# A change to a kernel

A Trainium2 kernel in raw Bass. Each change is traced through the code before it is run; then its result is given, and at the end why.

## The inputs

The reference program's inputs, by name, type and shape:

~~~text
x: float32 [4, 512, 512]
fside_BxS2xS2_0: float32 [4, 512, 512]
ctx_1024: float32 [4, 512, 256]
L0_ffn_gate_w: float32 [8, 512]
L0_ffn_w1: float32 [8, 512, 2048]
L0_ffn_b1: float32 [8, 2048]
L0_ffn_w2: float32 [8, 2048, 512]
L0_ffn_b2: float32 [8, 512]
~~~

## The kernel

This version passes the check below. Parts that the changes do not touch are left out, as marked.

~~~python
from contextlib import ExitStack
import concourse.bass as bass
from concourse import mybir
ALU = mybir.AluOpType
ACT = mybir.ActivationFunctionType
F32 = mybir.dt.float32
F32R = mybir.dt.float32r
BF16 = mybir.dt.bfloat16
U32 = mybir.dt.uint32
AX = mybir.AxisListType
ds = bass.ds
P = 128
QEPS = 1e-06
QMAX = 127.0
LN_EPS = 1e-05
ROUND = 12582912.0
EULER = 2.718281828459045
def xattn_ffn(
    nc: bass.Bass,
    x: bass.AP,
    gate_up: bass.AP,
    ctx_w: bass.AP,
# ... lines 23 to 28 left out
):
    B, T, D = x.shape
    O = gate_up.shape[1]
    I = ctx_w.shape[2]
    E, _, DFF = w1.shape
    TOPK = 2
    TT = T // P
    KD = D // P
    KI = I // P
    OT = O // P
    H = KD // 2
    NT = B * TT
    FW = 2 * P
    EP = DFF // FW
    PAIRS = TOPK * EP
    NU = PAIRS * 2
    assert O == 2 * I and T == 512 and D == 512 and OT == TT == KD == 4
    x_v = x.rearrange("b (p j) d -> b p j d", j=TT)
    out_v = out.rearrange("b (p j) d -> b p j d", j=TT)
# ... lines 48 to 52 left out
    with ExitStack() as ctx:
        def sb(name, shape, dt=F32, stack=ctx):
            return stack.enter_context(nc.sbuf_tensor(name, shape, dt))
        def sem(name):
            return ctx.enter_context(nc.semaphore(name))
        def each(name):
            return [sem(f"{name}{b}") for b in range(B)]
        slot = [ctx.enter_context(nc.psum_tensor(f"slot{i}", [P, 2, 512], F32)) for i in range(4)]
        bank = [slot[i // 2][:, i % 2, :] for i in range(8)]
        SLOT_USES = (
            ("w.3.0 c.1 x.2.1 p1.0.1 wq1.1.0 x.3.1 a.0 r1.3 p1.2.1 s1.3 wq1.3.0 xq1.3.1 p1.3.0 wq2.1 c.3 a.3 xq2.2 "
# ... lines 64 to 70 left out
        )
        SLOTS = [uses.split() for uses in SLOT_USES]
        ALL_DRAINED = [len(uses) for uses in SLOTS]
        def place(use):
            for i, uses in enumerate(SLOTS):
                if use in uses:
                    return i, uses.index(use)
        res = sb("res", [P, NT, D])
        N_OP = 14
        B11H, B11L, B21H, B21L, B22H, B22L, T1H, T1L, T3H, T3L, T2H, T2L, T4L, T4H = range(N_OP)
        HI_AT = ((B11H, B21H), (T1L, B22H))
        LO_AT = ((B11L, B21L), (T3L, B22L))
        FULL_AT = ((T2H, T4H), (T1H, T3H))
        ident = sb("ident", [P, P])
        ones = sb("ones", [P, P])
        iota = sb("iota", [P, 2 * E])
        neg_half = sb("neg_half", [P, 4])
        half = sb("half", [P, 4])
        euler = sb("euler", [P, NT])
        gwt = sb("gwt", [P, KD, 2 * E], F32R)
        gwt_full = sb("gwt_full", [P, KD, E])
        tok_sum = sb("tok_sum", [P, KD, B])
        tok_total = sb("tok_total", [P, KD])
        sum_row = sb("sum_row", [P, E])
        top_v = sb("top_v", [P, 8])
        top_i = sb("top_i", [P, 8], U32)
        top_f = sb("top_f", [P, 8])
        onehot = sb("onehot", [P, TOPK, 2 * E])
        picked = sb("picked", [P, NT, 2 * E])
        lk = sb("lk", [P, TOPK, NT])
        lmin = sb("lmin", [P, NT])
        lmax = sb("lmax", [P, NT])
        lsub = sb("lsub", [P, NT])
        lpow = sb("lpow", [P, NT])
        is_top = sb("is_top", [P, TOPK, NT])
        lexp = sb("lexp", [P, TOPK, NT])
        lden = sb("lden", [P, NT])
        lrec = sb("lrec", [P, NT])
        rw = sb("rw", [P, PAIRS, NT])
        b1_rows = sb("b1_rows", [E * DFF // P, P])
        b1_all = sb("b1_all", [P, E * DFF // P])
        gelu_warm = sb("gelu_warm", [P, 1])
        b1_col = sb("b1_col", [P, NU])
        b1_now = sb("b1_now", [P, 2])
        early = ExitStack()
        def batch_sb(name, shape, dt=F32):
            return [sb(f"{name}{b}", shape, dt, early) for b in range(B)]
        xf = [sb(f"xf{tp}", [P, N_OP, H * T], F32, early) for tp in range(2)]
        def part(tp, i, n=1):
            return xf[tp][:, i:i + n, :].rearrange("p o t -> p (o t)")
        wv = batch_sb("wv", [P, OT, D])
        cv = batch_sb("cv", [P, OT, I])
        wsc_row = batch_sb("wsc_row", [P, O])
        stats = batch_sb("stats", [P, TT, 6])
        mv = batch_sb("mv", [P, TT, 2])
# ... lines 126 to 137 left out
        rscale = batch_sb("rscale", [P, 2, TT])
        gw_rows = wsc_row[0][0:E, :]
        XV_AT = ((B11H, 2), (B21H, 2), (B22H, 2), (T2L, 2))
        XQ_AT = (T2H, T1H, T3H, T2L)
        WQ_AT = (T4H, T1L, T3L, T4L)
# ... lines 143 to 148 left out
        def whole(tp, i):
            return xo[tp][:, i, :, :].rearrange("p k t -> p (k t)")
# ... lines 151 to 159 left out
        h_lo = sb("h_lo", [P, 4, T], F32R)
# ... lines 161 to 165 left out
        def block_a(f, h):
            return raw1[:, H * h:H * h + H, f * P:f * P + P]
        A11, A12, A21, A22 = block_a(0, 0), block_a(0, 1), block_a(1, 0), block_a(1, 1)
        S1, S2, S3, S4 = (ssum[:, i, :, :] for i in range(4))
        A_PLAIN = (A11, A12, A21, A22)
        A_OF = (A11, S2, A12, S3, S1, A22, S4)
        T_ORDER = (1, 3, 4, 5)
        B_OF = ((B11H, B11L), (T2H, T2L), (B21H, B21L), (T3H, T3L), (T1H, T1L), (T4H, T4L), (B22H, B22L))
# ... lines 174 to 194 left out
        top_ready = sem("top_ready")
        logcol_ps, lsub_ready, lexp_ready = sem("logcol_ps"), sem("lsub_ready"), sem("lexp_ready")
        raw1_load, raw2_load = sem("raw1_load"), sem("raw2_load")
        b1_load, b2_load = sem("b1_load"), sem("b2_load")
# ... lines 199 to 203 left out
        hid_ready, h_ready = sem("hid_ready"), sem("h_ready")
        y_ready, y_free = sem("y_ready"), sem("y_free")
        stored = sem("stored")
        x_bank, p_bank, w_bank, y_bank = bank[0], bank[1], bank[2], bank[4:8]
        TILES = ((0, 0), (1, 0), (1, 1), (0, 1))
        TILE_BANK = (x_bank, p_bank, w_bank, x_bank)
        b1_bank = bank[7][:, P:2 * P]
        block = ctx.enter_context(nc.Block())
        @block.sync
# ... lines 213 to 215 left out
            def load_x(b):
                sp.dma_start(res[:, b * TT:(b + 1) * TT, :], x_v[b]).then_inc(x_load[b], 16)
            def load_w(b):
                sp.dma_start(wv[b][:, :, :], wt_v[b]).then_inc(w_load[b], 16)
# ... lines 220 to 230 left out
            def value_of(k):
                return sp.value_load(top_i[0:1, k:k + 1], min_val=0, max_val=E - 1)
            expert = [value_of(0)]
            def load_w1(p):
                sp.dma_start(raw1[:, :, :], w1_v[ds(expert[p // EP], 1), p % EP].rearrange("e p k f -> (e p) k f")
                             ).then_inc(raw1_load, 16)
            def load_w2(p):
                sp.dma_start(raw2[:, :, :], w2_v[ds(expert[p // EP], 1), p % EP].rearrange("e f r d -> (e f) r d")
                             ).then_inc(raw2_load, 16)
# ... lines 240 to 262 left out
        def _(pool):
# ... lines 264 to 267 left out
            g.memset(neg_half[:, :], -0.5)
            g.memset(euler[:, :], EULER)
            g.iota(iota[:, :], pattern=[[0, 2], [1, E]], base=0, channel_multiplier=0,
                   allow_small_or_imprecise_dtypes=True)
            pool.wait_ge(pool_link, 1)
            g.affine_select(out=ident[:, :], in_=ident[:, :], compare_op=ALU.not_equal, fill=1.0, base=0,
                            pattern=[[-1, P]], channel_multiplier=1).then_inc(consts_ready, 1)
            def inv_std(b, c):
                pool.wait_ge(var_ready[b], c)
                g.tensor_tensor(rstd[c - 1][b][:, :], var_e[c - 1][b][:, :], neg_half[:, :], ALU.pow
                                ).then_inc(rstd_ready[b], 1)
                pool.wait_ge(rstd_ready[b], c)
                g.tensor_tensor(nmr[c - 1][b][:, :], nmean[c - 1][b][:, :], rstd[c - 1][b][:, :], ALU.mult
                                ).then_inc(nmr_ready[b], 1)
            def root(b, c):
                n = KD if c == 1 else KI
                pool.wait_ge(ratio_ready[b], c)
                g.tensor_tensor(sroot[b][:, 0:n], ratio[b][:, 0:n], half[:, 0:n], ALU.pow).then_inc(root_ready[b], 1)
            def smooth_weight(b, c):
                w, n = (wv[b], D) if c == 1 else (cv[b], I)
                pool.wait_ge(srow_ready[b], c)
                for j in range(OT):
                    g.tensor_tensor(w[:, j, :], w[:, j, :], rows[b][:, 0:n], ALU.mult).then_inc(wmul_ready[b], 1)
            def round_weight(b, c):
                w = wv[b] if c == 1 else cv[b]
                pool.wait_ge(wscale_ready[b], c)
                for j in range(OT):
                    g.tensor_scalar(w[:, j, :], w[:, j, :], rscale[b][:, 1, j:j + 1], ROUND, ALU.mult, ALU.add
                                    ).then_inc(wr_ready[b], 1)
            def gate_up_product(b, h):
                for j in range(H * h, H * h + H):
                    pool.wait_ge(silu_ready[b], j + 1)
                    g.tensor_tensor(xv[b][:, j, 0:I], xv[b][:, j, 0:I], xv[b][:, j, I:O], ALU.mult
                                    ).then_inc(a_ready[b], 1)
            def add_residual(b, h):
                slot_i, n = place(f"p2.{b}.{h}")
                pool.wait_ge(drained[slot_i], n + 1)
                for j in range(H * h, H * h + H):
                    r = res[:, b * TT + j, :]
                    g.tensor_tensor(r, r, wv[b][:, j, :], ALU.add).then_inc(res_added[b], 1)
# ... lines 308 to 334 left out
            add_residual(0, 0)
            round_weight(1, 2)
            add_residual(0, 1)
            root(2, 2)
            gate_up_product(3, 0)
            gate_up_product(3, 1)
            inv_std(0, 2)
            smooth_weight(2, 2)
            add_residual(1, 0)
            round_weight(2, 2)
            root(3, 2)
            smooth_weight(3, 2)
            add_residual(1, 1)
            round_weight(3, 2)
            add_residual(2, 0)
            inv_std(1, 2)
            add_residual(2, 1)
            add_residual(3, 0)
            inv_std(2, 2)
            inv_std(3, 2)
            pool.sem_inc(sums_ready, 4)
            pool.wait_ge(lsub_ready, 1)
            g.tensor_tensor(lpow[:, :], euler[:, :], lsub[:, :], ALU.pow).then_inc(lexp_ready, 1)
            def hid_lo(p, tp, i):
                pool.wait_ge(hid_ready, 8 + 8 * (2 * p + tp) + 2 * i + 2)
                g.tensor_tensor(h_lo[:, i, :], hid[i][:, :], h_hi[:, i, :].bitcast(F32), ALU.subtract
                                ).then_inc(h_ready, 1)
            def weight_sums(p):
                pool.wait_ge(raw1_in, p + 1)
                g.tensor_tensor(S1, A21, A22, ALU.add).then_inc(sums_ready, 1)
                pool.wait_ge(sums_ready, 4 * p + 5)
                g.tensor_tensor(S2, S1, A11, ALU.subtract).then_inc(sums_ready, 1)
                g.tensor_tensor(S3, A11, A21, ALU.subtract).then_inc(sums_ready, 1)
                pool.wait_ge(sums_ready, 4 * p + 6)
                g.tensor_tensor(S4, A12, S2, ALU.subtract).then_inc(sums_ready, 1)
            def weight_lo(p, i):
                pool.wait_ge(a_hi_ready, 7 * p + 7 + i + 1)
                g.tensor_tensor(a_lo[:, i, :, :], A_OF[i], a_hi[:, i, :, :].bitcast(F32), ALU.subtract
                                ).then_inc(a_ops_ready, 1)
            def down_lo(p, n, f):
                pool.wait_ge(w2_hi_ready, 2 * p + 2 + n + 1)
                g.tensor_tensor(w2_lo[:, f, :], raw2[:, f, :], w2_hi[:, f, :].bitcast(F32), ALU.subtract
                                ).then_inc(w2_ready, 1)
            def pair(p, final):
                for i in range(4):
                    hid_lo(p, 0, i)
                if not final:
                    weight_sums(p)
                    weight_lo(p, 0)
                hid_lo(p, 1, 0)
                if not final:
                    weight_lo(p, 1)
                    weight_lo(p, 2)
                hid_lo(p, 1, 1)
                hid_lo(p, 1, 2)
                hid_lo(p, 1, 3)
                if not final:
                    weight_lo(p, 3)
                    weight_lo(p, 4)
                    weight_lo(p, 5)
                    weight_lo(p, 6)
                    down_lo(p, 0, 1)
                    down_lo(p, 1, 0)
            def first_pair():
                for i in range(4):
                    hid_lo(0, 0, i)
                weight_sums(0)
                for i in range(4):
                    hid_lo(0, 1, i)
                for i in range(7):
                    weight_lo(0, i)
                down_lo(0, 0, 1)
                down_lo(0, 1, 0)
            first_pair()
            with pool.Fori(1, PAIRS - 1) as p:
                pair(p, False)
            pair(PAIRS - 1, True)
        @block.tensor
        def _(pe):
            t = nc.tensor
            pe.wait_ge(consts_ready, 1)
            pe.wait_ge(gw_load, 16)
            for k in range(KD):
                last = t.transpose(bank[7][:, k * E:(k + 1) * E], gw_rows[:, k * P:(k + 1) * P], ident[0:E, 0:E])
            pe.wait_ge(b1_load, 16)
            t.transpose(b1_bank, b1_rows[:, :], ident[:, :]).then_inc(gwt_ps, 1)
            pe.wait_ge(gwt_ready, 1)
            def fill(use):
                i, n = place(use)
                if n:
                    pe.wait_ge(drained[i], n)
                return slot[i], filled[i]
            def emptied(use):
                i, n = place(use)
                pe.wait_ge(drained[i], n + 1)
            def raw_weight(b, h):
                pe.wait_ge(w_load[b], 16)
                ps, full = fill(f"w.{b}.{h}")
                for k in range(H):
                    for j in range(OT):
                        at = (H * h + k) * P
                        last = t.transpose(ps[:, k, j * P:(j + 1) * P], wv[b][:, j, at:at + P], ident[:, :])
                last.then_inc(full, 1)
            def raw_context(b):
                pe.wait_ge(c_load[b], 16)
                ps, full = fill(f"c.{b}")
                for k in range(KI):
                    for j in range(OT):
                        last = t.transpose(ps[:, k, j * P:(j + 1) * P], cv[b][:, j, k * P:(k + 1) * P], ident[:, :])
                last.then_inc(full, 1)
            def normed(b, h):
                ps, full = fill(f"x.{b}.{h}")
                for j in range(TT):
                    pe.wait_ge(xn_ready[b], j + 1)
                    for k in range(H):
                        at = (H * h + k) * P
                        last = t.transpose(ps[:, k, j * P:(j + 1) * P], xv[b][:, j, at:at + P], ident[:, :])
                last.then_inc(full, 1)
            def spread(dst, col):
                return t.transpose(dst, col.to_broadcast([P, P]), ident[:, :])
            def smooth_rows(b, c):
                n = KD if c == 1 else KI
                pe.wait_ge(smooth_ready[b], c)
                ps, full = fill(f"r{c}.{b}")
                for w in range(2):
                    for k in range(n):
                        last = spread(ps[:, w, k * P:(k + 1) * P], smooth[b][:, w, k:k + 1])
                last.then_inc(full, 1)
            def rounded_x(b, c, h):
                ps, full = fill(f"xq{c}.{b}.{h}" if c == 1 else f"xq2.{b}")
                for j in range(TT):
                    pe.wait_ge(xr_ready[b], TT * (c - 1) + j + 1)
                    for k in range(H):
                        at = (H * h + k) * P
                        last = t.transpose(ps[:, k, j * P:(j + 1) * P], xv[b][:, j, at:at + P], ident[:, :])
                last.then_inc(full, 1)
            def rounded_w(b, c, h):
                w = wv[b] if c == 1 else cv[b]
                ps, full = fill(f"wq{c}.{b}.{h}" if c == 1 else f"wq2.{b}")
                for j in range(OT):
                    pe.wait_ge(wr_ready[b], OT * (c - 1) + j + 1)
                    for k in range(H):
                        at = (H * h + k) * P
                        last = t.transpose(ps[:, k, j * P:(j + 1) * P], w[:, j, at:at + P], ident[:, :])
                last.then_inc(full, 1)
            def scale_row(b, c):
                pe.wait_ge(wscale_ready[b], c)
                ps, full = fill(f"s{c}.{b}")
                for j in range(OT):
                    last = spread(ps[:, 0, j * P:(j + 1) * P], scale[b][:, 1, j:j + 1])
                last.then_inc(full, 1)
            def product(b, c, h):
                n = KD if c == 1 else KI
                for k in range(n // H):
                    emptied(f"xq{c}.{b}.{k}" if c == 1 else f"xq2.{b}")
                    emptied(f"wq{c}.{b}.{k}" if c == 1 else f"wq2.{b}")
                ps, full = fill(f"p{c}.{b}.{h}")
                for j in range(H):
                    at = (H * h + j) * P
                    for k in range(n):
                        last = t.matmul(ps[:, j, :], xq[b][:, k, at:at + P], wq[b][:, k, :],
                                        start=(k == 0), stop=(k == n - 1))
                last.then_inc(full, 1)
            def gated(b):
                ps, full = fill(f"a.{b}")
                for j in range(TT):
                    pe.wait_ge(a_ready[b], j + 1)
                    for k in range(KI):
                        last = t.transpose(ps[:, k, j * P:(j + 1) * P], xv[b][:, j, k * P:(k + 1) * P], ident[:, :])
                last.then_inc(full, 1)
            def normed2(b, h):
                ps, full = fill(f"y.{b}.{h}")
                for j in range(TT):
                    if b == B - 1 and j >= H:
                        pe.wait_ge(xn_last, j - H + 1)
                    else:
                        pe.wait_ge(xn2_ready[b], j + 1)
                    for k in range(H):
                        at = (H * h + k) * P
                        last = t.transpose(ps[:, k, j * P:(j + 1) * P], xv[b][:, j, at:at + P], ident[:, :])
                last.then_inc(full, 1)
            def router(b):
                ps, full = fill(f"r.{b}")
                n = 0
                for h in range(KD // H):
                    pe.wait_ge(lo_ready[b], h + 1)
                    hi, lo = HI_AT[b % 2][h], LO_AT[b % 2][h]
                    for k in range(H):
                        for rows_used, v in ((2 * E, hi), (E, lo)):
                            last = t.matmul(ps[0:rows_used, 0, :], gwt[:, H * h + k, 0:rows_used],
                                            xo[b // 2][:, v, k, :], start=(n == 0), stop=(n == 2 * KD - 1),
                                            skip_group_check=True)
                            n += 1
                last.then_inc(full, 1)
            def expert_sums():
                pe.wait_ge(tok_ready, 1)
                ps, full = fill("e")
                for k in range(KD):
                    last = t.matmul(ps[:, 0, 0:E], tok_total[:, k:k + 1].to_broadcast([P, P]), gwt_full[:, k, :],
                                    start=(k == 0), stop=(k == KD - 1))
                last.then_inc(full, 1)
            def logit_columns(b):
                if b == 0:
                    emptied("e")
                emptied(f"r.{b}")
                for j in range(TT):
                    at = (b * TT + j) * 2 * E
                    last = t.transpose(bank[3][:, at:at + 2 * E], wsc_row[b][0:2 * E, j * P:j * P + P],
                                       ident[0:2 * E, 0:2 * E])
                last.then_inc(logcol_ps, 1)
            raw_weight(0, 0)
            raw_weight(0, 1)
            raw_weight(1, 0)
            raw_weight(1, 1)
            normed(0, 0)
            normed(0, 1)
            raw_weight(2, 0)
            normed(1, 0)
            normed(1, 1)
            raw_weight(3, 0)
            smooth_rows(0, 1)
            raw_weight(3, 1)
            raw_context(1)
            raw_weight(2, 1)
            raw_context(0)
            scale_row(0, 1)
            normed(2, 0)
            smooth_rows(1, 1)
            normed(2, 1)
# ... lines 564 to 632 left out
            expert_sums()
            router(0)
            router(1)
            router(2)
            def strassen(p, tp, i, dst, start, first):
                if tp == 0:
                    pe.wait_ge(a_ops_ready, 7 * p + i + 1)
                if first and i in T_ORDER:
                    pe.wait_ge(t_ready[tp], T_ORDER.index(i) + 1)
                hi, lo = B_OF[i]
                n = 0
                for k in range(H):
                    for a, v in ((a_hi, hi), (a_hi, lo), (a_lo, hi)):
                        last = t.matmul(dst, a[:, i, k, :], xo[tp][:, v, k, :], start=(start and n == 0),
                                        stop=(n == 3 * H - 1), skip_group_check=True)
                        n += 1
                last.then_inc(prod_done, 1)
            def down(p, tp, s, i, f, start):
                q = 2 * p + tp
                pe.wait_ge(h_ready, 4 + 4 * q + i + 1)
                for j in range(TT):
# ... lines 654 to 656 left out
                    for a, v in ((h_hi, w2_hi), (h_hi, w2_lo), (h_lo, w2_hi)):
                        last = t.matmul(y_bank[j][:, :], a[:, i, j * P:(j + 1) * P], v[:, f, :],
                                        start=(start and n == 0), stop=(not start and n == 2),
                                        skip_group_check=True)
                        n += 1
# ... lines 662 to 664 left out
            def pair(p, first, final):
                for tp in range(2):
# ... lines 667 to 685 left out
                    last = down(p, tp, 1, 1, 1, True)
                    if tp == 1 and not final:
                        last.then_inc(w2_free, 1)
                    down(p, tp, 1, 3, 0, False)
            def plain(q, n):
                f, s = TILES[n]
                b = 2 * q + s
                m = 0
                for h in range(KD // H):
                    if q == 0:
                        pe.wait_ge(a_ops_ready, 2 * f + h + 1)
                    pe.wait_ge(lo_ready[b], h + 1)
                    hi, lo = HI_AT[s][h], LO_AT[s][h]
                    for k in range(H):
                        for a, v in ((a_hi, hi), (a_hi, lo), (a_lo, hi)):
                            last = t.matmul(TILE_BANK[n], a[:, 2 * f + h, k, :], xo[q][:, v, k, :],
                                            start=(m == 0), stop=(m == 3 * KD - 1))
                            m += 1
                last.then_inc(prod_done, 1 if n < 3 else 4)
            def first_pair():
                for tp in range(2):
                    pe.wait_ge(hid_ready, 8 + 8 * tp)
                    plain(tp, 0)
                    plain(tp, 1)
                    if tp == 0:
                        router(3)
                        for b in range(B):
                            logit_columns(b)
                    plain(tp, 2)
                    pe.wait_ge(hid_ready, 8 + 8 * tp + 2)
                    plain(tp, 3)
                    if tp == 0:
                        pe.wait_ge(w2_ready, 2)
                    down(0, tp, 0, 0, 0, True)
                    down(0, tp, 0, 1, 1, False)
                    last = down(0, tp, 1, 2, 1, True)
                    if tp == 1:
                        last.then_inc(w2_free, 1)
                    down(0, tp, 1, 3, 0, False)
                pe.wait_ge(hid_ready, 8 + 16)
            first_pair()
            pair(1, True, False)
            with pe.Fori(2, PAIRS - 1) as p:
                pair(p, False, False)
            pair(PAIRS - 1, False, True)
        @block.scalar
        def _(act):
            s = nc.scalar
            def normalise(b, c):
                act.wait_ge(nmr_ready[b], c)
                for j in range(H if c == 2 and b == B - 1 else TT):
                    s.activation(xv[b][:, j, :], res[:, b * TT + j, :], ACT.Identity, bias=nmr[c - 1][b][:, j:j + 1],
                                 scale=rstd[c - 1][b][:, j:j + 1]).then_inc(xn_ready[b] if c == 1 else xn2_ready[b], 1)
            sums = [0]
            def summed(ins):
                sums[0] += 1
                ins.then_inc(mom_link, 1)
                act.wait_ge(mom_link, sums[0])
# ... lines 744 to 756 left out
            def drain(use):
                i, n = place(use)
                act.wait_ge(filled[i], n + 1)
                return slot[i], drained[i]
            def keep_smooth_row(b, c):
                n = D if c == 1 else I
                ps, _ = drain(f"r{c}.{b}")
                s.copy(rows[b][:, 0:n], ps[:, 1, 0:n]).then_inc(srow_ready[b], 1)
            def round_x(b, c):
                n = D if c == 1 else I
                act.wait_ge(xscale_ready[b], c)
                for j in range(TT):
                    v = xv[b][:, j, 0:n]
                    s.activation(v, v, ACT.Copy, bias=ROUND, scale=rscale[b][:, 0, j:j + 1]).then_inc(xr_ready[b], 1)
            def integers_x(b, c, h):
                act.wait_ge(wmul_ready[b], OT * c)
                ps, empty = drain(f"xq{c}.{b}.{h}" if c == 1 else f"xq2.{b}")
                s.activation(xq[b][:, H * h:H * h + H, :], ps[:, :, :], ACT.Copy, bias=-ROUND).then_inc(empty, 1)
            def integers_w(b, c, h):
                ps, empty = drain(f"wq{c}.{b}.{h}" if c == 1 else f"wq2.{b}")
                s.activation(wq[b][:, H * h:H * h + H, :], ps[:, :, :], ACT.Copy, bias=-ROUND).then_inc(empty, 1)
            def keep_scale_row(b, c):
                ps, empty = drain(f"s{c}.{b}")
                s.copy(wsc_row[b][:, :], ps[:, 0, :]).then_inc(empty, 1)
            def gate(b, h):
                i, n = place(f"p1.{b}.{h}")
                act.wait_ge(drained[i], n + 1)
                for j in range(H * h, H * h + H):
                    s.activation(xv[b][:, j, 0:I], xv[b][:, j, 0:I], ACT.Silu).then_inc(silu_ready[b], 1)
            def keep_full(b, h):
                ps, empty = drain(f"y.{b}.{h}")
                for k in range(H):
                    ins = s.activation(part(b // 2, FULL_AT[b % 2][h])[:, k * T:(k + 1) * T], ps[:, k, :], ACT.Copy,
                                       accum_out=tok_sum[:, H * h + k, b:b + 1])
                ins.then_inc(empty, 1)
            def keep_summed(b, h):
                ps, empty = drain(f"y.{b}.{h}")
                act.wait_ge(part_ready[b], 1)
                s.copy(part(b // 2, FULL_AT[b % 2][h]), ps[:, :, :].rearrange("p k t -> p (k t)")).then_inc(empty, 1)
            def keep_hi(b, h):
                i, n = place(f"y.{b}.{h}")
                act.wait_ge(drained[i], n + 1)
                s.copy(whole(b // 2, HI_AT[b % 2][h]), part(b // 2, FULL_AT[b % 2][h])).then_inc(hi_ready[b], 1)
            def operand_hi(tp, at, sums):
                hi, lo = at
                act.wait_ge(tsum_ready[tp], sums)
                s.copy(whole(tp, hi), part(tp, lo)).then_inc(thi_ready[tp], 1)
            def keep_logits(b):
                ps, empty = drain(f"r.{b}")
                s.copy(wsc_row[b][0:2 * E, :], ps[0:2 * E, 0, :]).then_inc(empty, 1)
            def plain_hi(i):
                s.copy(a_hi[:, i, :, :], A_PLAIN[i]).then_inc(a_hi_ready, 1 if i < 3 else 4)
            def weight_hi(i):
                s.copy(a_hi[:, i, :, :], A_OF[i]).then_inc(a_hi_ready, 1)
            def down_hi(f):
                s.copy(w2_hi[:, f, :], raw2[:, f, :]).then_inc(w2_hi_ready, 1)
            act.wait_ge(consts_ready, 1)
            s.preload_act_table(ACT.Silu)
            moments(0, 1)
            moments(1, 1)
            normalise(0, 1)
            normalise(1, 1)
            moments(3, 1)
            keep_smooth_row(0, 1)
            moments(2, 1)
            normalise(3, 1)
            normalise(2, 1)
            keep_scale_row(0, 1)
            round_x(0, 1)
            keep_smooth_row(1, 1)
            integers_x(0, 1, 0)
# ... lines 828 to 872 left out
            keep_full(0, 1)
            keep_hi(0, 0)
            keep_hi(0, 1)
            integers_x(2, 2, 0)
            integers_w(2, 2, 0)
            keep_smooth_row(3, 2)
            keep_scale_row(2, 2)
            round_x(3, 2)
            keep_scale_row(3, 2)
            integers_x(3, 2, 0)
            integers_w(3, 2, 0)
            normalise(1, 2)
            keep_full(1, 0)
            keep_full(1, 1)
            keep_hi(1, 0)
            keep_hi(1, 1)
            normalise(2, 2)
            normalise(3, 2)
            keep_full(2, 0)
            keep_full(3, 0)
            keep_summed(2, 1)
            keep_summed(3, 1)
            s.activation(gelu_warm[:, :], half[:, 0:1], ACT.Gelu_apprx_tanh)
            keep_logits(0)
            keep_hi(2, 0)
            keep_hi(2, 1)
            keep_logits(1)
            keep_hi(3, 0)
            keep_hi(3, 1)
            act.sem_inc(hid_ready, 8)
            act.sem_inc(e1_ready, 2)
            act.wait_ge(raw1_load, 16)
            for i in range(4):
                plain_hi(i)
            keep_logits(2)
            act.wait_ge(raw2_load, 16)
            down_hi(1)
            down_hi(0)
            def gelu(p, i, f, src):
                bias = b1_now[:, f:f + 1]
                s.activation(h_hi[:, i, :], src, ACT.Gelu_apprx_tanh, bias=bias).then_inc(hid_ready, 1)
                s.activation(hid[i][:, :], src, ACT.Gelu_apprx_tanh, bias=bias).then_inc(hid_ready, 1)
            def first_pair():
                act.wait_ge(b1_ready, 1)
                s.copy(b1_now[:, :], b1_col[:, 0:2]).then_inc(b1_ready, 1)
                act.wait_ge(b1_ready, 2)
                for tp in range(2):
                    act.wait_ge(h_ready, 4 + 4 * tp)
                    for n in range(4):
                        act.wait_ge(prod_done, 7 * tp + n + 1)
                        gelu(0, n, TILES[n][0], TILE_BANK[n])
                        if tp == 0 and n == 1:
                            keep_logits(3)
                    if tp == 1:
                        operand_hi(0, (T2H, T2L), 4)
                        operand_hi(0, (T3H, T3L), 4)
                        operand_hi(0, (T1H, T1L), 4)
                        operand_hi(0, (T4H, T4L), 4)
                act.wait_ge(prod_done, 14)
                act.wait_ge(sums_ready, 8)
                for i in range(7):
                    weight_hi(i)
                act.wait_ge(raw2_in, 1)
                act.wait_ge(w2_free, 1)
                down_hi(1)
                act.wait_ge(y_ready, 16)
                down_hi(0)
            def pair(p, first, final):
                for tp in range(2):
                    q = 2 * p + tp
                    refill = tp == 1 and not final
                    def next_hi(i):
                        if refill:
                            act.wait_ge(prod_done, 14 * p + 7 + i + 1)
                            weight_hi(i)
                    act.wait_ge(prod_done, 7 * q + 1)
                    act.wait_ge(h_ready, 4 + 4 * q)
                    s.copy(e1[:, :], x_bank).then_inc(e1_ready, 1)
                    if tp == 0:
                        s.copy(b1_now[:, :], b1_col[:, ds(2 * p, 2)]).then_inc(b1_ready, 1)
                        act.wait_ge(b1_ready, p + 2)
                    if refill:
# ... lines 955 to 957 left out
                    gelu(p, 0, 0, x_bank)
                    if first and tp == 0:
                        operand_hi(1, (T2H, T2L), 4)
                        operand_hi(1, (T3H, T3L), 4)
# ... lines 962 to 969 left out
                    gelu(p, 3, 0, e2[:, :])
                    if first and tp == 0:
                        operand_hi(1, (T1H, T1L), 4)
                        operand_hi(1, (T4H, T4L), 4)
# ... lines 974 to 987 left out
        def _(dve):
            v = nc.vector
            chain = [0]
            def link(ins):
                chain[0] += 1
                ins.then_inc(dve_link, 1)
                dve.wait_ge(dve_link, chain[0])
            dve.wait_ge(gwt_ps, 1)
            g_ps = bank[7][:, 0:KD * E].rearrange("p (k e) -> p k e", e=E)
            link(v.tensor_copy(gwt[:, :, 0:E], g_ps))
            v.tensor_copy(gwt_full[:, :, :], g_ps)
            v.tensor_copy(b1_all[:, :], b1_bank)
            v.tensor_tensor(gwt[:, :, E:2 * E], g_ps, gwt[:, :, 0:E].bitcast(F32), ALU.subtract).then_inc(gwt_ready, 1)
            def drain(use):
                i, n = place(use)
                dve.wait_ge(filled[i], n + 1)
                return slot[i], drained[i]
            def emptied(use):
                i, n = place(use)
                dve.wait_ge(drained[i], n + 1)
            def moments(b, c):
                if c == 1:
                    dve.wait_ge(x_load[b], 16)
                for j in range(TT):
                    if c == 2 and b == B - 1 and j >= H:
                        dve.wait_ge(res_last, j - H + 1)
                    elif c == 2:
# ... lines 1015 to 1022 left out
            def abs_max(dst, src):
                return v.tensor_reduce(dst, src, AX.X, ALU.max, apply_absolute_value=True)
            def amax_w(b, h):
                ps, empty = drain(f"w.{b}.{h}")
                abs_max(peak[0][b][:, 1, H * h:H * h + H], ps[:, :, :]).then_inc(empty, 1)
            def amax_c(b):
                ps, empty = drain(f"c.{b}")
                abs_max(peak[1][b][:, 1, :], ps[:, :, :]).then_inc(empty, 1)
            def amax_x(b, h):
                ps, empty = drain(f"x.{b}.{h}")
                abs_max(peak[0][b][:, 0, H * h:H * h + H], ps[:, :, :]).then_inc(empty, 1)
            def ratio_of(b, c, n):
                link(v.tensor_scalar(clip[b][:, :, 0:n], peak[c - 1][b][:, :, :], QEPS, None, ALU.max))
                link(v.reciprocal(crec[b][:, 0:n], clip[b][:, 1, 0:n]))
                v.tensor_tensor(ratio[b][:, 0:n], clip[b][:, 0, 0:n], crec[b][:, 0:n], ALU.mult
                                ).then_inc(ratio_ready[b], 1)
            def ratio_x(b):
                for h in range(KD // H):
                    emptied(f"w.{b}.{h}")
                    emptied(f"x.{b}.{h}")
                ratio_of(b, 1, KD)
            def ratio_a(b):
                ps, empty = drain(f"a.{b}")
                abs_max(peak[1][b][:, 0, :], ps[:, :, :]).then_inc(empty, 1)
                emptied(f"a.{b}")
                emptied(f"c.{b}")
                ratio_of(b, 2, KI)
            def inverse(b, c):
                n = KD if c == 1 else KI
                dve.wait_ge(root_ready[b], c)
                link(v.tensor_scalar(smooth[b][:, 1, 0:n], sroot[b][:, 0:n], QEPS, None, ALU.max))
                v.reciprocal(smooth[b][:, 0, 0:n], smooth[b][:, 1, 0:n]).then_inc(smooth_ready[b], 1)
            def row_scales(b, m, w, ready):
                link(abs_max(rmax[b][:, w, :], m))
                link(v.tensor_scalar(scale[b][:, w, :], rmax[b][:, w, :], QEPS, 1.0 / QMAX, ALU.max, ALU.mult))
                v.reciprocal(rscale[b][:, w, :], scale[b][:, w, :]).then_inc(ready[b], 1)
            def smooth_x(b, c):
                n = D if c == 1 else I
                dve.wait_ge(srow_ready[b], c)
                ps, empty = drain(f"r{c}.{b}")
                row = ps[:, 0:1, 0:n].to_broadcast([P, TT, n])
                m = xv[b][:, :, 0:n]
                v.tensor_tensor(m, m, row, ALU.mult).then_inc(empty, 1)
                emptied(f"r{c}.{b}")
                row_scales(b, m, 0, xscale_ready)
            def scale_w(b, c):
                dve.wait_ge(wmul_ready[b], OT * c)
                row_scales(b, (wv if c == 1 else cv)[b][:, :, :], 1, wscale_ready)
            def dequant(b, c, h):
                emptied(f"s{c}.{b}")
                ps, empty = drain(f"p{c}.{b}.{h}")
                dst = xv[b] if c == 1 else wv[b]
                for j in range(H):
                    ins = v.scalar_tensor_tensor(out=dst[:, H * h + j, :], in0=ps[:, j, :],
                                                 scalar=scale[b][:, 0, H * h + j:H * h + j + 1], in1=wsc_row[b][:, :],
                                                 op0=ALU.mult, op1=ALU.mult)
                ins.then_inc(empty, 1)
            def keep_lo(b, h):
                dve.wait_ge(hi_ready[b], h + 1)
                tp, p = b // 2, b % 2
                v.tensor_tensor(whole(tp, LO_AT[p][h]), part(tp, FULL_AT[p][h]),
                                whole(tp, HI_AT[p][h]).bitcast(F32), ALU.subtract).then_inc(lo_ready[b], 1)
            def difference(tp, n, dst, a, c, op=ALU.subtract):
                v.tensor_tensor(part(tp, dst), part(tp, a), part(tp, c), op).then_inc(tsum_ready[tp], 1)
                dve.wait_ge(tsum_ready[tp], n)
            def last_operands(tp):
                difference(tp, 1, T2L, T3H, T1H)
                difference(tp, 2, T2L, T2L, T2H, ALU.add)
            def middle_operands(tp, n):
                if n == 3:
                    dve.wait_ge(prod_done, 7 + 7 * tp)
                    difference(tp, 3, T1L, T1H, T2H)
                else:
                    difference(tp, 4, T3L, T3H, T1H)
            def fourth_operand(tp):
                v.tensor_tensor(part(tp, T4L), part(tp, T4H), part(tp, T2L), ALU.subtract).then_inc(t4_sum, 1)
                dve.wait_ge(t4_sum, tp + 1)
            def operand_lo(tp, n):
                hi, lo = ((T2H, T2L), (T3H, T3L), (T1H, T1L), (T4H, T4L))[n]
                dve.wait_ge(thi_ready[tp], n + 1)
                v.tensor_tensor(whole(tp, lo), part(tp, lo), whole(tp, hi).bitcast(F32), ALU.subtract
                                ).then_inc(t_ready[tp], 1)
            def normalise_last():
                b = B - 1
                dve.wait_ge(nmr_ready[b], 2)
                for j in range(H, TT):
                    v.tensor_scalar(xv[b][:, j, :], res[:, b * TT + j, :], rstd[1][b][:, j:j + 1],
                                    nmr[1][b][:, j:j + 1], ALU.mult, ALU.add).then_inc(xn_last, 1)
            def add_last_residual():
                emptied(f"p2.{B - 1}.1")
                for j in range(H, TT):
                    r = res[:, (B - 1) * TT + j, :]
                    v.tensor_tensor(r, r, wv[B - 1][:, j, :], ALU.add).then_inc(res_last, 1)
            def token_sums(b):
                ps, _ = drain(f"y.{b}.1")
                v.tensor_reduce(tok_sum[:, H:2 * H, b], ps[:, :, :], AX.X, ALU.add).then_inc(part_ready[b], 1)
            def token_total():
                for b in range(B):
                    emptied(f"y.{b}.0")
                for b in range(2):
                    emptied(f"y.{b}.1")
                    dve.wait_ge(part_ready[2 + b], 1)
                v.tensor_reduce(tok_total[:, :], tok_sum[:, :, :], AX.X, ALU.add).then_inc(tok_ready, 1)
            def choose_experts():
                ps, empty = drain("e")
                v.tensor_copy(sum_row[:, :], ps[:, 0, 0:E]).then_inc(empty, 1)
                emptied("e")
                link(v.max(top_v[:, :], sum_row[:, :]))
                v.max_index(top_i[:, :], top_v[:, :], sum_row[:, :]).then_inc(top_ready, 1)
            def pick_experts():
                dve.wait_ge(top_ready, 1)
                link(v.tensor_copy(top_f[:, :], top_i[:, :]))
                for k in range(TOPK):
                    link(v.tensor_scalar(onehot[:, k, :], iota[:, :], top_f[:, k:k + 1], None, ALU.is_equal))
            def pick_logits():
                dve.wait_ge(logcol_ps, B)
                cols = bank[3][:, 0:2 * NT * E].rearrange("p (n e) -> p n e", e=2 * E)
                for k in range(TOPK):
                    link(v.tensor_tensor(picked[:, :, :], cols,
                                         onehot[:, k:k + 1, :].to_broadcast([P, NT, 2 * E]), ALU.mult))
                    link(v.tensor_reduce(lk[:, k, :], picked[:, :, :], AX.X, ALU.add))
                v.tensor_tensor(lmin[:, :], lk[:, 0, :], lk[:, 1, :], ALU.min)
                link(v.tensor_tensor(lmax[:, :], lk[:, 0, :], lk[:, 1, :], ALU.max))
                v.tensor_tensor(lsub[:, :], lmin[:, :], lmax[:, :], ALU.subtract).then_inc(lsub_ready, 1)
                v.tensor_tensor(is_top[:, 0, :], lk[:, 0, :], lk[:, 1, :], ALU.is_ge)
                link(v.tensor_tensor(is_top[:, 1, :], lk[:, 1, :], lk[:, 0, :], ALU.is_ge))
            def pick_bias():
                rows_of = b1_all[:, :].rearrange("p (e u) -> p u e", e=E)
                for k in range(TOPK):
                    link(v.tensor_tensor(picked[:, :, 0:E], rows_of,
                                         onehot[:, k:k + 1, 0:E].to_broadcast([P, 2 * EP, E]), ALU.mult))
                    link(v.tensor_reduce(b1_col[:, 2 * k * EP:2 * (k + 1) * EP], picked[:, :, 0:E], AX.X, ALU.add))
                dve.sem_inc(b1_ready, 1)
            def first_weights():
                for i in range(4):
                    dve.wait_ge(a_hi_ready, i + 1)
                    v.tensor_tensor(a_lo[:, i, :, :], A_PLAIN[i], a_hi[:, i, :, :].bitcast(F32), ALU.subtract
                                    ).then_inc(a_ops_ready, 1 if i < 3 else 4)
            def first_down_weights():
                dve.wait_ge(raw2_load, 16)
                for n, f in enumerate((1, 0)):
                    dve.wait_ge(w2_hi_ready, n + 1)
                    v.tensor_tensor(w2_lo[:, f, :], raw2[:, f, :], w2_hi[:, f, :].bitcast(F32), ALU.subtract
                                    ).then_inc(w2_ready, 1)
# ... lines 1167 to 1230 left out
            smooth_x(3, 2)
            scale_w(3, 2)
            dequant(2, 2, 0)
            moments(1, 2)
            dequant(2, 2, 1)
            dequant(3, 2, 0)
            dequant(3, 2, 1)
            add_last_residual()
            moments(2, 2)
            moments(3, 2)
            keep_lo(0, 0)
            normalise_last()
            keep_lo(0, 1)
            token_sums(2)
            token_sums(3)
            token_total()
            keep_lo(1, 0)
            choose_experts()
            dve.sem_inc(comb_ready, 15)
            dve.sem_inc(h_ready, 4)
            keep_lo(1, 1)
            pick_experts()
            pick_bias()
            keep_lo(2, 0)
            keep_lo(2, 1)
            first_weights()
            keep_lo(3, 0)
            keep_lo(3, 1)
            first_down_weights()
            pick_logits()
            def token_weights():
                dve.wait_ge(lexp_ready, 1)
                for k in range(TOPK):
                    v.tensor_tensor(lexp[:, k, :], lpow[:, :], is_top[:, k, :], ALU.max)
                link(v.tensor_scalar(lden[:, :], lpow[:, :], 1.0, None, ALU.add))
                link(v.reciprocal(lrec[:, :], lden[:, :]))
                for k in range(TOPK):
                    ins = v.tensor_tensor(rw[:, k * EP:(k + 1) * EP, :], lexp[:, k:k + 1, :].to_broadcast([P, EP, NT]),
                                          lrec[:, :].unsqueeze(1).to_broadcast([P, EP, NT]), ALU.mult)
                link(ins)
            def bias_rows(p):
                dve.wait_ge(y_free, TT + NT * p + 2 * TT)
                for k in range(TOPK):
                    r = res[:, ds(p, 1), :].rearrange("p o d -> p (o d)")
                    weight = rw[:, k * EP, ds(p, 1)]
                    v.scalar_tensor_tensor(out=r, in0=b2_row[:, k, :], scalar=weight, in1=r,
                                           op0=ALU.mult, op1=ALU.add).then_inc(dve_link, 1)
                    dve.wait_ge(dve_link, chain[0] + TOPK * p + k + 1)
            def outputs(p, tp):
                for s in range(2):
                    for j in range(TT):
                        n = (2 * tp + s) * TT + j
                        dve.wait_ge(y_ready, NT * p + n + 1)
                        r = res[:, n, :]
                        v.scalar_tensor_tensor(out=r, in0=y_bank[j][:, :],
                                               scalar=rw[:, ds(p, 1), n:n + 1].rearrange("p a b -> p (a b)"),
                                               in1=r, op0=ALU.mult, op1=ALU.add).then_inc(y_free, 1)
            def first_pair():
                last_operands(0)
                fourth_operand(0)
                last_operands(1)
                fourth_operand(1)
                token_weights()
                outputs(0, 0)
                middle_operands(0, 3)
                middle_operands(0, 4)
                for n in range(4):
                    operand_lo(0, n)
                dve.wait_ge(b2_load, 16 * TOPK)
                bias_rows(0)
                outputs(0, 1)
            def pair(p, first, final):
                for tp in range(2):
                    q = 2 * p + tp
                    def combine(dst, src, other):
                        v.tensor_tensor(dst[:, :], src, other[:, :], ALU.add).then_inc(comb_ready, 1)
                    dve.wait_ge(prod_done, 7 * q + 2)
                    dve.wait_ge(e1_ready, q + 1)
                    dve.wait_ge(h_ready, 4 + 4 * q)
                    combine(e2, p_bank, e1)
                    if first and tp == 0:
                        middle_operands(1, 3)
                        middle_operands(1, 4)
                    dve.wait_ge(prod_done, 7 * q + 4)
                    combine(e3, p_bank, e1)
                    dve.wait_ge(prod_done, 7 * q + 5)
                    dve.wait_ge(comb_ready, 5 + 5 * q + 2)
                    combine(e3, w_bank, e3)
                    dve.wait_ge(prod_done, 7 * q + 6)
                    combine(e1, p_bank, e1)
                    dve.wait_ge(prod_done, 7 * q + 7)
                    combine(e2, w_bank, e2)
                    if first and tp == 0:
                        operand_lo(1, 0)
                        operand_lo(1, 1)
                    if tp == 1:
                        bias_rows(p)
                    outputs(p, tp)
                    if first and tp == 0:
                        operand_lo(1, 2)
                        operand_lo(1, 3)
            first_pair()
            pair(1, True, False)
# ... lines 1334 to 1336 left out
LINKS = 44
_INS = ["x", "fside_BxS2xS2_0", "ctx_1024", "L0_ffn_gate_w", "L0_ffn_w1", "L0_ffn_b1", "L0_ffn_w2", "L0_ffn_b2"]
_OUT = (4, 512, 512)
def kernel(**inputs):
# ... lines 1341 to 1345 left out
    for name in _INS:
        a = np.ascontiguousarray(inputs[name])
        arrays[f"in_{name}"] = a
        args.append(nc.dram_tensor(f"in_{name}", a.shape, mybir.dt.from_np(a.dtype), kind="ExternalInput").ap())
    args.append(nc.dram_tensor("out_x", _OUT, F32, kind="ExternalOutput").ap())
# ... lines 1351 to 1354 left out
~~~

## The check

Each version is built for the chip and then run in the instruction-level simulator with its race detector on. The run must end, and the outputs must be finite and agree with the reference within bounds. A version can fail by a data race, a semaphore race, a deadlock, NaN or inf, wrong values, a read of memory that it has not written, or a refusal by the build. The simulator fills memory that was never written with NaN and refuses most reads of bytes that still belong to an earlier tile. The race detector takes semaphore waits and drains, with what follows from them, as order. Queue order serves between TensorE's matmuls and transposes, except in the row-tile case below; on another engine it does not order a compute instruction's write after an earlier compute instruction's read, whatever the distance. It also counts as data races, when nothing orders them, two engines on one PSUM bank and 32-partition quadrant, reads included; two matmuls from different row tiles of one tiling mode into one bank and quadrant; and two Pool instructions in which different Q7 cores both read or both write the same 16 partitions, the cores being counted from each operand's start partition. A wait on an engine's compute instruction covers its earlier compute instructions. Most reads of SBUF or PSUM bytes last written under another tensor's name are refused, padding included.

## Change 1, to the kernel above

~~~diff
--- before.py
+++ after.py
@@ -89,6 +89,7 @@
         euler = sb("euler", [P, NT])
         gwt = sb("gwt", [P, KD, 2 * E], F32R)
         gwt_full = sb("gwt_full", [P, KD, E])
+        logits = sb("logits", [2 * E, B, T])
         tok_sum = sb("tok_sum", [P, KD, B])
         tok_total = sb("tok_total", [P, KD])
         sum_row = sb("sum_row", [P, E])
@@ -353,8 +354,6 @@
             inv_std(2, 2)
             inv_std(3, 2)
             pool.sem_inc(sums_ready, 4)
-            pool.wait_ge(lsub_ready, 1)
-            g.tensor_tensor(lpow[:, :], euler[:, :], lsub[:, :], ALU.pow).then_inc(lexp_ready, 1)
             def hid_lo(p, tp, i):
                 pool.wait_ge(hid_ready, 8 + 8 * (2 * p + tp) + 2 * i + 2)
                 g.tensor_tensor(h_lo[:, i, :], hid[i][:, :], h_hi[:, i, :].bitcast(F32), ALU.subtract
@@ -396,8 +395,12 @@
                     down_lo(p, 0, 1)
                     down_lo(p, 1, 0)
             def first_pair():
-                for i in range(4):
-                    hid_lo(0, 0, i)
+                hid_lo(0, 0, 0)
+                hid_lo(0, 0, 1)
+                pool.wait_ge(lsub_ready, 1)
+                g.tensor_tensor(lpow[:, :], euler[:, :], lsub[:, :], ALU.pow).then_inc(lexp_ready, 1)
+                hid_lo(0, 0, 2)
+                hid_lo(0, 0, 3)
                 weight_sums(0)
                 for i in range(4):
                     hid_lo(0, 1, i)
@@ -539,7 +542,7 @@
                 emptied(f"r.{b}")
                 for j in range(TT):
                     at = (b * TT + j) * 2 * E
-                    last = t.transpose(bank[3][:, at:at + 2 * E], wsc_row[b][0:2 * E, j * P:j * P + P],
+                    last = t.transpose(bank[3][:, at:at + 2 * E], logits[:, b, j * P:j * P + P],
                                        ident[0:2 * E, 0:2 * E])
                 last.then_inc(logcol_ps, 1)
             raw_weight(0, 0)
@@ -706,9 +709,10 @@
                 for tp in range(2):
                     pe.wait_ge(hid_ready, 8 + 8 * tp)
                     plain(tp, 0)
+                    if tp == 0:
+                        router(3)
                     plain(tp, 1)
                     if tp == 0:
-                        router(3)
                         for b in range(B):
                             logit_columns(b)
                     plain(tp, 2)
@@ -803,7 +807,7 @@
                 s.copy(whole(tp, hi), part(tp, lo)).then_inc(thi_ready[tp], 1)
             def keep_logits(b):
                 ps, empty = drain(f"r.{b}")
-                s.copy(wsc_row[b][0:2 * E, :], ps[0:2 * E, 0, :]).then_inc(empty, 1)
+                s.copy(logits[:, b, :], ps[0:2 * E, 0, :]).then_inc(empty, 1)
             def plain_hi(i):
                 s.copy(a_hi[:, i, :, :], A_PLAIN[i]).then_inc(a_hi_ready, 1 if i < 3 else 4)
             def weight_hi(i):
@@ -892,13 +896,13 @@
             keep_full(3, 0)
             keep_summed(2, 1)
             keep_summed(3, 1)
+            keep_hi(2, 0)
+            keep_hi(2, 1)
+            keep_hi(3, 0)
+            keep_hi(3, 1)
             s.activation(gelu_warm[:, :], half[:, 0:1], ACT.Gelu_apprx_tanh)
             keep_logits(0)
-            keep_hi(2, 0)
-            keep_hi(2, 1)
             keep_logits(1)
-            keep_hi(3, 0)
-            keep_hi(3, 1)
             act.sem_inc(hid_ready, 8)
             act.sem_inc(e1_ready, 2)
             act.wait_ge(raw1_load, 16)
@@ -921,9 +925,9 @@
                     for n in range(4):
                         act.wait_ge(prod_done, 7 * tp + n + 1)
                         gelu(0, n, TILES[n][0], TILE_BANK[n])
-                        if tp == 0 and n == 1:
+                        if tp == 0 and n == 0:
                             keep_logits(3)
-                    if tp == 1:
+                    if tp == 0:
                         operand_hi(0, (T2H, T2L), 4)
                         operand_hi(0, (T3H, T3L), 4)
                         operand_hi(0, (T1H, T1L), 4)
@@ -1249,13 +1253,13 @@
             dve.sem_inc(comb_ready, 15)
             dve.sem_inc(h_ready, 4)
             keep_lo(1, 1)
-            pick_experts()
-            pick_bias()
             keep_lo(2, 0)
             keep_lo(2, 1)
+            pick_experts()
+            keep_lo(3, 0)
             first_weights()
-            keep_lo(3, 0)
             keep_lo(3, 1)
+            pick_bias()
             first_down_weights()
             pick_logits()
             def token_weights():
@@ -1288,14 +1292,14 @@
             def first_pair():
                 last_operands(0)
                 fourth_operand(0)
+                middle_operands(0, 3)
+                middle_operands(0, 4)
+                token_weights()
+                outputs(0, 0)
+                for n in range(4):
+                    operand_lo(0, n)
                 last_operands(1)
                 fourth_operand(1)
-                token_weights()
-                outputs(0, 0)
-                middle_operands(0, 3)
-                middle_operands(0, 4)
-                for n in range(4):
-                    operand_lo(0, n)
                 dve.wait_ge(b2_load, 16 * TOPK)
                 bias_rows(0)
                 outputs(0, 1)
~~~

### Trace

1. The diff, hunk by hunk.
   - New SBUF tensor `logits`, `[2 * E, B, T]` F32, on the outer stack.
   - Pool: the `lsub_ready` wait and the `lpow` op leave the place before `first_pair`, and reappear after `hid_lo(0, 0, 1)`.
   - PE `logit_columns` reads `logits[:, b, ...]` in place of `wsc_row[b]`.
   - PE `router(3)` moves from after `plain(0, 1)` to after `plain(0, 0)`.
   - ACT `keep_logits` writes `logits`.
   - ACT: the four `keep_hi(2/3, ·)` move ahead of `gelu_warm` and `keep_logits(0)`.
   - ACT: `keep_logits(3)` comes after tile n=0, and the four `operand_hi(0, ...)` go from the tp=1 trip to the tp=0 trip.
   - DVE: `pick_experts`, `pick_bias`, `first_weights` and `keep_lo(3, ·)` are reordered.
   - DVE `first_pair`: `middle_operands(0, ·)` and `operand_lo(0, ·)` come earlier, `last_operands(1)` and `fourth_operand(1)` later.

2. `logits` size. B=4 by `_OUT` and T=512, so each partition takes 4·512·4 = 8192 bytes. The Bass allocator reserves a tensor's bytes on all 128 partitions even when fewer are named. The tensor is made by `sb(...)` with the default stack, so it is live beside the `early` buffers. Does it fit?

3. Printed large buffers, bytes per partition.
   - `res`: 16·512·4 = 32768.
   - `xf`: 2·14·1024·4 = 114688.
   - `wv`: 4·4·512·4 = 32768.
   - `cv`: I = O/2 = 256 because `sum` shapes follow `O == 2 * I` and O = 4·128, so 4·4·256·4 = 16384.
   - `wsc_row`: 4·512·4 = 8192.
   - Sum: 204800, exactly 200 KiB.

4. Small buffers. `picked` takes the product of `rows_of` and `onehot`, with u = DFF/P, so DFF/P = NT = 16, DFF = 2048, EP = 8, PAIRS = 16. `b1_rows` has E·16 partitions, so E is at most 8; take E=8.
   - `ident`, `ones`: 1024. `iota` 64, `neg_half` and `half` 32, `euler` 64, `gwt` 256, `gwt_full` 128: running 1568.
   - `tok_sum` 64, `tok_total` 16, `sum_row` 32, the three `top_` 96, `onehot` 128, `picked` 1024: running 2928.
   - `lk` 128, four `l...` 256, `is_top` 128, `lexp` 128, `lden` and `lrec` 128: running 3696.
   - `rw` 1024, `b1_rows` 512, `b1_all` 512, `gelu_warm` 4, `b1_col` 128, `b1_now` 8: running 5884.
   - `stats` 384, `mv` 128, `rscale` 128: 640.

   Printed total before the change: 204800 + 5884 + 640 = 211324.

5. The Trainium skill, on the SBUF page, gives 224 KiB active per partition and about 208 KiB usable once the 16 KiB DMA-descriptor scratch is taken, which is 212992 bytes. Before the change the printed buffers leave about 1,500 bytes for the small unseen ones. After it they come to 211324 + 8192 = 219516, which is about 6,700 over. The large buffers with `logits` alone come to 212992, already about the whole limit. A smaller E moves the sum by only a few hundred bytes.

6. Could the limit be the full 224 KiB (229376)? The second phase can be estimated: `raw1` 4, `raw2` 4, `ssum` 4, `a_hi` and `a_lo` 14, `w2_hi` and `w2_lo` 8, `h_hi` and `h_lo` 16, `hid` 8, `e1` to `e3` 6, `b2_row` 4 KiB: 68 KiB if each has its own bytes. With `res`, `xf` and the permanent small ones (153340) that is 222972 before and 231164 after, over 224 KiB too. Correction to any certainty here: lines 126 to 137, 143 to 148, 151 to 159 and 161 to 165 are left out, and some of these may be views of others (`e2` and a `hid` entry, for one). The before-sum of 222972 exceeds 208 KiB, so either sharing exists or the limit is higher. The space question stays a strong suspicion rather than a proof.

7. `logits` operands. `s.copy(logits[:, b, :], ps[0:2 * E, 0, :])` is PSUM to SBUF on ACT, legal. The transpose reads `[2E, 128]` with `ident[0:2E, 0:2E]`. `emptied(f"r.{b}")` waits for the copy, so every byte is written under that name before PE reads it.

8. `router(3)` moved. Does it clobber a live bank? `fill` waits for earlier uses of its slot. Before the change, it already ran before ACT was sure to have read bank 0, so a passing version cannot have r.3 there; its slot line is left out. ACT drains it after `gelu` n=0, which needs `prod_done` 1 only, and `plain(0, 2)` on `w_bank` follows `emptied("r.3")`. That closes without a cycle: `router(3)` needs `lo_ready[3]` = 2, and `keep_lo(3, 1)` waits only on `hi_ready[3]`.

9. `pick_bias` later: `act.wait_ge(b1_ready, 1)` stands in `first_pair`, after `plain_hi` and `down_hi`, while DVE's `first_weights` needs only `plain_hi`. No cycle. The number of `link` calls is unchanged.

10. Pool: `hid_lo(0, 0, 1)` needs `hid_ready` 12, from tile n=1. `lpow` then needs `pick_logits`, hence `logcol_ps` 4, which PE gives after `plain(0, 1)`. The downs wait for `hid_lo(0, 0, 2)`, but nothing before `lsub` waits for a down. Did the early `lsub` wait protect `wsc_row` under `h_lo`? PE no longer reads `wsc_row` for the columns, so that need is gone.

11. Operands of tp=0. `middle_operands(0, 3)` waits `prod_done` 7, which `plain(0, 3)` brings with its +4, so T1L and T3L have been read by PE. `operand_hi` waits `tsum_ready[0]` 4; DVE reaches it after `fourth_operand(0)` waited on `t4_sum`, so T2H, T3H, T1H and T4H have been read. The earlier ACT reads in `keep_hi` are covered through `hi_ready` and the DVE `keep_lo` ahead of `tsum_ready`. `operand_lo` n=0..3 matches the order T2, T3, T1, T4 of `thi_ready`. The tp=1 sums are still ready before `middle_operands(1, 3)`.

12. `keep_hi(2/3, ·)` earlier: they wait for the `y` slots drained by `keep_full` and `keep_summed`, and those fills follow PE's last reads of `xv`. Their slots are not written by them, so `drained` counts stand.

13. Weighing. Synchronisation closes everywhere printed. The one place that does not is 8192 bytes per partition of new SBUF beside 211324 printed bytes, against about 212992 usable. Allocation precedes any run, so this would be met first. The forecast is a refusal for lack of space, with the doubt of step 6 about the limit and hidden sharing.

Verdict before the run: the build refuses it (chance of passing: 33 in 100).

### Result

The version passed the check. It also gave the right result on a Trainium2 chip.

## Why change 1 passed

A near version failed with a data race:

~~~text
RaceCondition: Single-core race (core 0)
WRITE(h_lo) without proper synchronization with prior op READ(wsc_row0) which is PE instruction #690, but this WRITE is only synchronized with PE instructions through #689.
Prior Instruction I-1761 :  PE Matmult wait:S[drained0]>=24 out=[dt.float32@slot1_set+512:[[1024, 128], [1, 16]]] in=[dt.float32@ident_set:[[128, 16], [1, 16]], dt.float32@wsc_row0_set:[[512, 16], [1, 128]]] start_tensor_calc=True stop_tensor_calc=True is_transpose=True tile_size=(32, 128) tile_position=(0, 0) 
[cut]
~~~

From that version to this one:

~~~diff
--- before.py
+++ after.py
@@ -90,4 +90,5 @@
         gwt = sb("gwt", [P, KD, 2 * E], F32R)
         gwt_full = sb("gwt_full", [P, KD, E])
+        logits = sb("logits", [2 * E, B, T])
         tok_sum = sb("tok_sum", [P, KD, B])
         tok_total = sb("tok_total", [P, KD])
@@ -542,5 +543,5 @@
                 for j in range(TT):
                     at = (b * TT + j) * 2 * E
-                    last = t.transpose(bank[3][:, at:at + 2 * E], wsc_row[b][0:2 * E, j * P:j * P + P],
+                    last = t.transpose(bank[3][:, at:at + 2 * E], logits[:, b, j * P:j * P + P],
                                        ident[0:2 * E, 0:2 * E])
                 last.then_inc(logcol_ps, 1)
@@ -807,5 +808,5 @@
             def keep_logits(b):
                 ps, empty = drain(f"r.{b}")
-                s.copy(wsc_row[b][0:2 * E, :], ps[0:2 * E, 0, :]).then_inc(empty, 1)
+                s.copy(logits[:, b, :], ps[0:2 * E, 0, :]).then_inc(empty, 1)
             def plain_hi(i):
                 s.copy(a_hi[:, i, :, :], A_PLAIN[i]).then_inc(a_hi_ready, 1 if i < 3 else 4)
~~~

The place most exposed is Pool's `lsub_ready` wait, now after `hid_lo(0, 0, 1)`. Before the change that wait preceded every `hid_lo`. Since `lsub` needs `logcol_ps`, it ordered all `h_lo` writes after PE's `logit_columns` reads of `wsc_row`.

The near version's message blames WRITE(h_lo) against PE #690, which reads `wsc_row0`: the two names share bytes. #690 writes `slot1_set+512` with 16 columns, so it is the first transpose of `logit_columns(0)`. The write is synchronised through #689, likely the end of `plain(0, 1)`. The message does not name the Pool instruction; likely it is `hid_lo(0, 0, 1)`, whose wait `hid_ready` 12 follows from `prod_done` 2 and covers nothing later on PE.

This version writes `s.copy(logits[:, b, :], ...)` and transposes `logits[:, b, j * P:j * P + P]`. `logits` is allocated on the outer stack, so it is not among the `early` buffers, and the late PE reads of `wsc_row` are gone. `emptied(f"r.{b}")` orders each `logits` copy before its transposes. The earlier DVE reads in `dequant` are already behind Pool through `inv_std(3, 2)`.

The deciding rule is the check's: a write must be ordered after earlier reads of the same bytes. The message supplies the aliasing.

The trace in hindsight. Step 10 met the real risk and closed it correctly: "PE no longer reads `wsc_row` for the columns". The forecast went wrong in steps 5 and 13, which took "against about 212992 usable" as what the build enforces.

The arithmetic recounts: 211324 printed bytes before, 219516 after, and the message's 16 columns confirm E=8. The build accepted it, so the skill page's figure of about 208 KiB usable did not bind here, while 219516 lies under the page's 224 KiB active (229376). The scratch is smaller here than the page's 16 KiB: `kernel` passes `dynamic_dma_scratch_size=1024`, in lines left out above.

Step 6's totals, 222972 and 231164, assumed separate bytes for the later buffers. They leave `wv`, `cv` and `wsc_row` out, so the reuse of those freed `early` bytes was already counted. Since 231164 is over 229376 and the build accepted the kernel, some of the later buffers likely share bytes with each other, as step 6 itself allowed. Step 6 called space a suspicion; step 13 then ranked it first.

Step 8 holds: before the change nothing ordered `router(3)` after ACT's read of bank 0, so a version that passes the race check cannot have r.3 in slot 0, and the cycle check is right too.

Two small slips changed nothing. Step 5's "only a few hundred bytes" is too low, since the printed tensors sized by E hold 2144 bytes at E=8 and E=4 would save 1072. In step 10 only the downs with i=2 and i=3 need `hid_lo(0, 0, 2)`; the first two wait for `h_ready` 5 and 6, which `hid_lo(0, 0, 0)` and `hid_lo(0, 0, 1)` give.

To carry over. When a wait is moved later past writes to a buffer that reuses freed bytes, list the reads of the old tensor which that wait had ordered, and check that each is gone or ordered otherwise. Do not treat the approximate 208 KiB figure as the build's hard limit in a kernel that sets a smaller DMA scratch than the page's 16 KiB, as this one does.
